# A change to a kernel

A Trainium2 kernel in raw Bass. Each change is traced through the code before it is run; then its result is given, and at the end why.

## The inputs

From the reference program:

~~~python
kernel_name = 'mk_adj_resnorm_d2_adj_r2_546a28'
_drawn_inputs = setup_inputs
def setup_inputs(seed: int=0):
    np.random.seed(seed)
    _w = jnp.asarray
    def _rec_inputs():
        import jax
        import jax.numpy as jnp
        _gk = jax.random.key(seed)
        x = -0.0004776 + 1.001 * jax.random.normal(jax.random.fold_in(_gk, 1), (1354, 512), jnp.float32)
        _a = jax.random.bernoulli(jax.random.fold_in(_gk, 2), 0.00295421, (1354, 1354))
        _a = jnp.logical_or(_a, jnp.eye(1354, dtype=bool))
        _af = _a.astype(jnp.float32)
        adj = _af
        return (x, adj)
    x, adj = _rec_inputs()
    def _L0_gnn_setup():
        import jax, jax.numpy as jnp
        import numpy as np
        N, H, E, HEADS = (1500, 512, 10000, 8)
        DK = H // HEADS
        key = jax.random.key(seed)
        k1, k2, k3, k4 = jax.random.split(key, 4)
        inst_feature = jax.random.normal(k1, (N, H), dtype=jnp.float32)
        rel_pair_index = jax.random.randint(k2, (E, 2), 0, N, dtype=jnp.int64)
        agg = jnp.zeros((N, N), dtype=jnp.float32)
        agg = agg.at[rel_pair_index[:, 0], rel_pair_index[:, 1]].set(1.0)
        agg = agg.at[jnp.arange(N), jnp.arange(N)].set(1.0)
        std = float(np.sqrt(2.0 / (H + DK)))
        Wq = jax.random.normal(k3, (H, H), dtype=jnp.float32) * std
        Wk = jax.random.normal(k4, (H, H), dtype=jnp.float32) * std
        bq = jnp.zeros((H,), dtype=jnp.float32)
        bk = jnp.zeros((H,), dtype=jnp.float32)
        return {'inst_feature': inst_feature, 'aggregator_matrix': agg, 'rel_pair_index': rel_pair_index, 'Wq': Wq, 'bq': bq, 'Wk': Wk, 'bk': bk}
    _L0_gnn_all = _L0_gnn_setup()
    _L0_gnn_in = {k: v for k, v in _L0_gnn_all.items() if k in ('rel_pair_index', 'Wq', 'bq', 'Wk', 'bk')}
    del _L0_gnn_all
    def _L1_gnn_setup():
        import jax, jax.numpy as jnp
        import numpy as np
        N = 4096
        IN_FEATURES = 512
        OUT_FEATURES = 512
        key = jax.random.key(seed)
        k_x, k_adj, k_w, k_b = jax.random.split(key, 4)
        x = jax.random.normal(k_x, (N, IN_FEATURES), dtype=jnp.float32)
        adj = jax.random.uniform(k_adj, (N, N), dtype=jnp.float32)
        stdv = 1.0 / np.sqrt(OUT_FEATURES)
        weight = jax.random.uniform(k_w, (IN_FEATURES, OUT_FEATURES), dtype=jnp.float32, minval=-stdv, maxval=stdv)
        bias = jax.random.uniform(k_b, (OUT_FEATURES,), dtype=jnp.float32, minval=-stdv, maxval=stdv)
        return {'x': x, 'adj': adj, 'weight': weight, 'bias': bias}
    _L1_gnn_all = _L1_gnn_setup()
    _L1_gnn_in = {k: v for k, v in _L1_gnn_all.items() if k in ('weight', 'bias')}
    del _L1_gnn_all
    return {'x': x, 'adj': adj, 'L0_gnn_rel_pair_index': _L0_gnn_in['rel_pair_index'], 'L0_gnn_Wq': _L0_gnn_in['Wq'], 'L0_gnn_bq': _L0_gnn_in['bq'], 'L0_gnn_Wk': _L0_gnn_in['Wk'], 'L0_gnn_bk': _L0_gnn_in['bk'], 'L1_gnn_weight': _L1_gnn_in['weight'], 'L1_gnn_bias': _L1_gnn_in['bias']}
def setup_inputs(seed=0):
    import zlib
    import numpy as np
    out = dict(_drawn_inputs(seed))
    spreads = {'L0_gnn_bq': (0.0, 2.0), 'L0_gnn_bk': (0.0, 2.0)}
    factors = {'L0_gnn_Wq': 40.394, 'L0_gnn_Wk': 46.139, 'L1_gnn_bias': 3.95}
    for name, (base, spread) in spreads.items():
        noise = np.random.default_rng([zlib.crc32(name.encode()), seed]).standard_normal(out[name].shape)
        drawn = base * np.exp(spread * noise) if base else spread * noise
        out[name] = jnp.asarray(drawn.astype(out[name].dtype))
    for name, factor in factors.items():
        out[name] = (out[name] * factor).astype(out[name].dtype)
    return out
~~~

## The kernel

This version passes the check below. Parts that the changes do not touch are left out, as marked.

~~~python
import numpy as np
import concourse.bass as bass
from concourse import mybir
from contextlib import ExitStack
N = 1354
H = 512
E = 10000
HEADS = 8
DK = H // HEADS
P = 128
T = (N + P - 1) // P
LAST = N - (T - 1) * P
NP = T * P
KF = H // P
EP = P
# ... lines 16 to 22 stand in the diff
HOT_PARTS = 3
# ... lines 24 to 31 stand in the diff
SPANS = [(0, 512), (512, 1024), (1024, N)]
UNITS = KF * len(SPANS)
HALF = H // 2
# ... lines 35 to 40 left out
XS = 64.0
WS = 256.0
WQS = 16.0
TINY = float(np.float32(1e-7))
A0 = float(np.float32(np.exp(-1e-7)))
EPS = 1e-5
FAR = 4096.0
GONE = -1e30
def resnorm_graph(nc, x, adj, pairs, pairs_left, b_qk, w1, b1, adj_t, adj_cols, wq_t, wk_t, adj_diag, out):
# ... lines 50 to 53 left out
    with ExitStack() as ctx:
        def sb(name, shape, dt=f32):
            return ctx.enter_context(nc.sbuf_tensor(name, shape, dt))
        def sem(name):
            return ctx.enter_context(nc.semaphore(name))
# ... lines 59 to 63 left out
        adj_flat = adj.rearrange("i (j o) -> (i j) o", o=1)
# ... lines 65 to 70 left out
        w1_raw = flat_stage[:, 0:KF * H].rearrange("p (k o) -> p k o", k=KF)
        col_rows = flat_stage[0:BIAS_ROW, KF * H:KF * H + N]
        counts = sb("counts", [P, T, 2])
        wraw = sb("wraw", [P, 3 * KF * H])
        wT = sb("wT", [P, 2, KF, H])
        whl = sb("whl", [P, 2, KF, H], f16)
# ... lines 77 to 81 left out
        two_c0, neg_c0, gain, inv, eps_row, diag_bit, power, aii_all = (co[:, n, :] for n in range(8))
# ... lines 83 to 87 left out
        folded = sb("folded", [P, P], i16)
        fold_in = sb("fold_in", [P, 2, P], i16)
        table = sb("table", [P, P], f16)
# ... lines 91 to 94 left out
        ones16 = sb("ones16", [P, P], f16)
        below16 = sb("below16", [P, P], f16)
        slot_of = sb("slot_of", [P, P], f16)
        slot_no = sb("slot_no", [P, P, TOP], f16)
        earlier = sb("earlier", [P, SLOTS])
# ... lines 100 to 112 left out
        ed_idx = sb("ed_idx", [P, EC], i32)
        ed_key = sb("ed_key", [P, EC])
        ed_adj = sb("ed_adj", [P, LOOKED])
        ed_bit = sb("ed_bit", [P, EC], i32)
        ed_word = sb("ed_word", [P, LEFT], i32)
        ed_junk = sb("ed_junk", [P, EC])
        ed_cand = sb("ed_cand", [P, EC])
        hot = sb("hot", [P, LEFT * EP], f16)
# ... lines 121 to 128 left out
        top_key = sb("top_key", [P, TOP])
        top_i = sb("top_i", [P, 4, TOP], i32)
        found = sb("found", [P, TOP])
        top3 = sb("top3", [P, TOP, 3], f16)
# ... lines 133 to 135 left out
        seen = sb("seen", [P, TOP])
        total = sb("total", [P, 1])
        pos = sb("pos", [P, 3, TOP])
# ... lines 139 to 144 left out
        at = 0
# ... lines 146 to 150 left out
        xsub, xobj, spread, same, keq, vsame, small = map(take, (H, H, H, P, SLOTS, P, 80))
# ... lines 152 to 158 left out
        bias_row = raw[0:1, 3 * KF * H - 2 * H:3 * KF * H - H]
        bias_hl = raw[0:1, 3 * KF * H - H:3 * KF * H].bitcast(f16).rearrange("p (a h) -> p a h", a=2)
# ... lines 161 to 175 left out
        acc = [ctx.enter_context(nc.psum_tensor(f"acc{i}", [P, 512], f32)) for i in range(5)]
        WORD, PRE, TOT, MANY, CMP = 0, EC, EC + TOP, EC + 2 * TOP, EC + 2 * TOP + 4
        edges_loaded, left_loaded, w1_loaded, wq_loaded, wk_loaded, bias_loaded = map(sem, ("edges_loaded", "left_loaded", "w1_loaded", "wq_loaded", "wk_loaded", "bias_loaded"))
        x_loaded = [sem(f"x_loaded{i}") for i in range(4)]
        adj_loaded = [sem(f"adj_loaded{i}") for i in range(RING)]
        diag_loaded, counts_stored, idx_ready, edges_looked_up = map(sem, ("diag_loaded", "counts_stored", "idx_ready", "edges_looked_up"))
        row_stored, col_stored, row_spread, col_spread = map(sem, ("row_stored", "col_stored", "row_spread", "col_spread"))
        y_stored = [sem(f"y_stored{i}") for i in range(YS)]
        pad_zeroed, consts, slot_consts, late_consts, bit_eye_ready = map(sem, ("pad_zeroed", "consts", "slot_consts", "late_consts", "bit_eye_ready"))
        dve_step, pool_step, edges_split = map(sem, ("dve_step", "pool_step", "edges_split"))
        x_hi, x_lo, w1_hi, w1_lo = map(sem, ("x_hi", "x_lo", "w1_hi", "w1_lo"))
        first_cast, adj_cast, words_done, words_folded, table_ready = map(sem, ("first_cast", "adj_cast", "words_done", "words_folded", "table_ready"))
        first_loaded = [sem(f"first_loaded{i}") for i in range(len(FIRST_PARTS))]
        hot_ready, looked, picked, selected = map(sem, ("hot_ready", "looked", "picked", "selected"))
        sums_done, coefs_ready = map(sem, ("sums_done", "coefs_ready"))
# ... lines 191 to 193 left out
        top_ready, top_found, flags_ready, numbered, onehot_ready, compacted = map(sem, ("top_ready", "top_found", "flags_ready", "numbered", "onehot_ready", "compacted"))
# ... lines 195 to 203 left out
        bias_row_loaded, bias_split, biased, ones_laid, out_done, z_ready, z_moments, z_root = map(sem, ("bias_row_loaded", "bias_split", "biased", "ones_laid", "out_done", "z_ready", "z_moments", "z_root"))
# ... lines 205 to 227 left out
        def general_sp(sp):
# ... lines 229 to 235 left out
            sp.wait_ge(map_marked, 16 * EC)
# ... lines 237 to 241 left out
        def general_pool(pool):
            pool.wait_ge(map_idx_ready, 1)
            pool.wait_ge(map_zeroed, 16 * T)
            for c in range(EC):
                nc.gpsimd.indirect_dma_start(
                    out=live_flat, out_offset=bass.IndirectOffsetOnAxis(ap=ed_idx[0:EP, c:c + 1], axis=0),
                    in_=ones[0:EP, 0:1], in_offset=None, bounds_check=N * N - 1, oob_is_err=False).then_inc(map_marked, 16)
                pool.wait_ge(map_marked, 16 * (c + 1))
            pool.wait_ge(turn, FINISHED)
        def general_pe(pe):
            mm = nc.tensor.matmul
# ... lines 253 to 333 left out
        def general_dve(dve):
# ... lines 335 to 338 left out
            def step(ins):
                nonlocal k
                k += 1
                ins.then_inc(general_step, 1)
                dve.wait_ge(general_step, base + k)
# ... lines 344 to 348 left out
            V.tensor_copy(ed_idx[0:EP], pos_all).then_inc(map_idx_ready, 1)
# ... lines 350 to 353 left out
            with dve.Fori(0, T) as t:
                at = KEYS + t * KEY_TURNS
                dve.wait_ge(turn, at)
                V.tensor_copy(d_x, x32[:, bass.ds(t, 1), :].rearrange("p o h -> p (o h)")).then_inc(turn, 1)
            s = d_s
            with dve.Fori(0, T) as t:
# ... lines 360 to 409 left out
                V.tensor_copy(x_sb[:, bass.ds(t, 1), :].rearrange("p o h -> p (o h)"), d_x1).then_inc(turn, 1)
# ... lines 411 to 418 left out
            V.memset(mix[:, :, :, N:NP], 0.0).then_inc(turn, 1)
# ... lines 420 to 444 left out
        def _(sp):
# ... lines 446 to 454 left out
            sp.dma_start(x_sb[64:LAST, T - 1, :], x[(T - 1) * P + 64:N, :]).then_inc(x_loaded[3], 16)
            def load_adj(t):
                if t >= RING + 2:
                    sp.wait_ge(adj_cast, t - RING - 1)
                elif t >= RING:
                    sp.wait_ge(first_cast, len(FIRST_PARTS))
                sp.dma_start(stage[:, t % RING, :], adj_t[t]).then_inc(adj_loaded[t % RING], 16)
            load_adj(2)
            sp.wait_ge(edges_split, 2)
            sp.dma_start(row_dram.rearrange("(c p) -> c p", c=LEFT), row16[:]).then_inc(row_stored, 16)
            sp.dma_start(col_dram.rearrange("(c p) -> c p", c=LEFT), col8[:]).then_inc(col_stored, 16)
# ... lines 466 to 476 stand in the diff
            sp.wait_ge(adj_cast, T - 2)
            sp.dma_start(w1_raw, w1.rearrange("(k p) o -> p k o", p=P)).then_inc(w1_loaded, 16)
            sp.dma_start(wT[:, 0], wq_t.rearrange("(k p) o -> p k o", p=P)).then_inc(wq_loaded, 16)
            sp.dma_start(wT[:, 1], wk_t.rearrange("(k p) o -> p k o", p=P)).then_inc(wk_loaded, 16)
            sp.wait_ge(bias_split, 2)
            sp.dma_start(stackR[BIAS_ROW:BIAS_ROW + 1, :, :], bias_hl[:, :, :]).then_inc(biased, 16)
# ... lines 483 to 494 left out
        def _(pool):
            nc.gpsimd.memset(x_sb[64:P, T - 1, :], 0.0).then_inc(pad_zeroed, 1)
            pool.wait_ge(pad_zeroed, 1)
            nc.gpsimd.memset(eps[:], EPS).then_inc(consts, 1)
            nc.gpsimd.memset(ones16[:], 1.0).then_inc(pool_step, 1)
# ... lines 500 to 502 left out
            nc.gpsimd.affine_select(out=ident16[:], in_=ones16[:], compare_op=ALU.is_equal, fill=0.0,
                                    base=0, pattern=[[-1, P]], channel_multiplier=1).then_inc(consts, 1)
            for k in range(T):
                nc.gpsimd.memset(power[:, k:k + 1], float(2 ** k)).then_inc(consts, 1)
# ... lines 507 to 509 left out
            nc.gpsimd.affine_select(out=ident[:], in_=ident[:], compare_op=ALU.not_equal, fill=1.0,
                                    base=0, pattern=[[-1, P]], channel_multiplier=1).then_inc(slot_consts, 1)
            nc.gpsimd.affine_select(out=below16[:], in_=ones16[:], compare_op=ALU.is_gt, fill=0.0,
                                    base=0, pattern=[[1, P]], channel_multiplier=-1).then_inc(slot_consts, 1)
            nc.gpsimd.iota(slot_of[:].rearrange("p (a b) -> p a b", a=2), pattern=[[0, 2], [1, SLOTS]], base=0, channel_multiplier=0,
                           allow_small_or_imprecise_dtypes=True).then_inc(slot_consts, 1)
            pool.wait_ge(idx_ready, 1)
            for c in range(LOOKED):
# ... lines 518 to 525 stand in the diff
                nc.gpsimd.affine_select(out=part, in_=part, compare_op=ALU.is_gt, fill=0.0,
                                        base=0, pattern=[[-1, SLOTS]], channel_multiplier=1).then_inc(late_consts, 1)
            pool.wait_ge(late_consts, 3)
# ... lines 529 to 539 stand in the diff
                in_offset=bass.IndirectOffsetOnAxis(ap=slot_i[:, 1:2], axis=0)).then_inc(xobj_in, 16)
            nc.gpsimd.indirect_dma_start(
                out=xsub, out_offset=None, in_=x,
                in_offset=bass.IndirectOffsetOnAxis(ap=slot_i[:, 0:1], axis=0)).then_inc(xsub_in, 16)
# ... lines 544 to 546 left out
            nc.gpsimd.indirect_dma_start(
                out=gsub, out_offset=None, in_=sums_dram,
                in_offset=bass.IndirectOffsetOnAxis(ap=slot_i[:, 0:1], axis=0)).then_inc(gsub_in, 16)
            pool.wait_ge(adj_cast, T - 2)
            nc.gpsimd.indirect_dma_start(
                out=col_rows, out_offset=None, in_=adj_cols,
                in_offset=bass.IndirectOffsetOnAxis(ap=slot_i[0:BIAS_ROW, 0:1], axis=0)).then_inc(cols_in, 16)
# ... lines 554 to 556 left out
            nc.gpsimd.tensor_copy(stackL[0:BIAS_ROW, 0:N], col_rows).then_inc(cols_laid, 1)
# ... lines 558 to 561 left out
        def _(act):
# ... lines 563 to 573 left out
            def high_x(g):
                act.wait_ge(x_loaded[g], 16 if g < 3 else 48)
                for t in range(*FIRST_PARTS[g]):
                    nc.scalar.mul(xs[:, 0, t, :], x_sb[:, t, :], XS).then_inc(x_hi, 1)
# ... lines 578 to 582 left out
            for k in range(T):
                nc.scalar.mul(bit_eye[:, k, 0:P], ident16[:], float(2 ** k)).then_inc(bit_eye_ready, 1)
# ... lines 585 to 589 left out
            for i in range(T):
                act.wait_ge(moments_ready, i + 1)
                act.wait_ge(coefs_ready, i + 1)
                root(st[:, i % 2], eps_row[:, i:i + 1]).then_inc(root_ready, 1)
# ... lines 594 to 596 left out
                if i == T - 1:
                    act.dma_start(sums_dram.rearrange("(t p) c -> p t c", p=P)[:, :, H:GW], counts[:, :, :]).then_inc(counts_stored, 16)
# ... lines 599 to 602 left out
                nc.scalar.mul(x1s[:, 0, i, :], x_sb[:, i, :], XS).then_inc(x1_hi, 1)
            def mix_high(u):
# ... lines 605 to 614 stand in the diff
            for b in range(2):
# ... lines 616 to 626 stand in the diff
            act.wait_ge(bias_loaded, 16)
            for k in range(KF):
                last = nc.scalar.activation(kT_slots[:, k * SLOTS:(k + 1) * SLOTS], tr[2][:, k * SLOTS:(k + 1) * SLOTS],
# ... lines 630 to 635 stand in the diff
            nc.scalar.activation(table_loader[:, 2:3], eps[:], ACT.Sqrt)
# ... lines 637 to 653 stand in the diff
            for t in range(T):
                act.wait_ge(z_moments, t + 1)
# ... lines 656 to 663 left out
        def _(dve):
            steps = 0
            def step(ins):
                nonlocal steps
                steps += 1
                ins.then_inc(dve_step, 1)
                dve.wait_ge(dve_step, steps)
# ... lines 671 to 674 left out
            step(V.tensor_scalar(o2, e, 0.0, float(N), ALU.is_lt, ALU.mult))
# ... lines 676 to 682 left out
            V.tensor_copy(ed_idx[0:EP], lin).then_inc(idx_ready, 1)
# ... lines 684 to 688 left out
            def split_left():
# ... lines 690 to 694 left out
                step(V.tensor_scalar(left_n, left_n, P - 1, None, ALU.bitwise_and))
                V.tensor_copy(row16[:], left_n[:, :, 0]).then_inc(edges_split, 1)
                V.tensor_copy(col8[:], left_n[:, :, 1]).then_inc(edges_split, 1)
            def edge_bits():
                whole, block_no = ed_n[0:EP, LOOKED:EC], ed_block[0:EP, LOOKED:EC]
                step(V.tensor_copy(whole, e[:, LOOKED:EC, 1]))
                step(V.tensor_scalar(block_no, whole, 7, 15, ALU.logical_shift_right, ALU.bitwise_and))
                step(V.tensor_scalar(block_no, block_no, 127, 1 << 23, ALU.add, ALU.mult))
                step(V.tensor_copy(ed_bit[0:EP, LOOKED:EC], block_no.bitcast(f32)))
            def split_x(t):
                dve.wait_ge(x_hi, t + 1)
                V.scalar_tensor_tensor(xs[:, 1, t, :], x_sb[:, t, :], XS, xs[:, 0, t, :],
                                       ALU.mult, ALU.subtract).then_inc(x_lo, 1)
            def fold(i):
                bank, new = tr[i % 2], fold_in[:, i % 2, :]
                dve.wait_ge(words_done, i + 1)
                V.tensor_copy(counts[:, i, 0:1], bank[:, P:P + 1]).then_inc(dve_step, 1)
                (V.scalar_tensor_tensor(folded[:] if i == 0 else new, ident16[:], diag_bit[:, i:i + 1], bank[:, 0:P], ALU.mult, ALU.add)
                 ).then_inc(words_folded, 1)
                if i:
                    dve.wait_ge(words_folded, i + 1)
# ... lines 716 to 728 stand in the diff
            def scale_shift(s):
                step(V.reciprocal(s[:, 8:9], s[:, 10:11]))
                return V.tensor_scalar(s[:, 9:10], s[:, 6:7], -1.0, s[:, 8:9], ALU.mult, ALU.mult)
            def hot_part(n):
                a, b = LEFT * EP * n // HOT_PARTS, LEFT * EP * (n + 1) // HOT_PARTS
                dve.wait_ge(row_spread, 16)
                V.tensor_scalar(hot[:, a:b], hot[:, a:b], row_no[:, 0:1], None, ALU.is_equal).then_inc(hot_ready, 1)
            def pick(n):
# ... lines 737 to 739 left out
                V.scalar_tensor_tensor(hot[:, part], cols[:, part], row_no[:, 0:1], bank[:, 0:part.stop - part.start],
                                       ALU.is_equal, ALU.mult).then_inc(picked, 1)
            def mix_low(u):
                i, j = SPANS[u // KF]
                dve.wait_ge(mix_hi, u + 1)
                V.scalar_tensor_tensor(mix[:, 1, u % KF, i:j], mix_bank(u)[:, 0:j - i], 1.0 / XS, mix[:, 0, u % KF, i:j],
                                       ALU.mult, ALU.subtract).then_inc(mix_lo, 1)
# ... lines 747 to 749 left out
            step(V.tensor_copy(counts[:, :, 1], aii_all))
            step(V.tensor_scalar(neg_c0, aii_all, XS, -XS / A0, ALU.mult, ALU.add))
            step(V.tensor_scalar(two_c0, neg_c0, -2.0, None, ALU.mult))
            step(V.scalar_tensor_tensor(diag_bit, aii_all, -1.0, power, ALU.mult, ALU.mult))
            split_left()
            for t in range(T):
# ... lines 756 to 762 stand in the diff
                dve.wait_ge(sums_done, i + 1)
                dve.wait_ge(coefs_ready, i + 1)
# ... lines 765 to 767 left out
                V.scalar_tensor_tensor(y4(i), sum_bank(i)[:, :], gain[:, i:i + 1], x_sb[:, i, :],
# ... lines 769 to 775 left out
                scale_shift(st[:, i % 2]).then_inc(stats_ready, 1)
            def low_x1(i):
# ... lines 778 to 840 stand in the diff
            step(V.tensor_scalar(pos[0:EP, 2], flag[0:EP], -FAR, FAR, ALU.mult, ALU.add))
            dve.wait_ge(numbered, 1)
            tot = acc[3][:, TOT:TOT + TOP]
            step(V.tensor_tensor_scan(seen[:], ones[:, 0:TOP], tot, 0.0, ALU.mult, ALU.add))
            step(V.tensor_tensor(pos[:, 0], seen[:], tot, ALU.subtract))
            step(V.tensor_tensor(pos[:, 1], pos[:, 0], acc[3][:, PRE:PRE + TOP], ALU.add))
            step(V.tensor_tensor(pos16[0:EP], pos[0:EP, 1], pos[0:EP, 2], ALU.add))
            V.tensor_tensor(onehot[0:EP].rearrange("p (f c) -> p f c", f=P), pos16[0:EP].unsqueeze(1).broadcast_to([EP, P, TOP]),
                            slot_no[0:EP], ALU.is_equal).then_inc(onehot_ready, 1)
            dve.wait_ge(compacted, 1)
            step(V.tensor_copy(slot[:, 0:3], acc[3][:, CMP:CMP + 3]))
            V.tensor_copy(slot_i[:], slot[:, 0:2]).then_inc(slot_idx_ready, 1)
            step(V.scalar_tensor_tensor(total[:], acc[3][:, MANY:MANY + 1], 2.0 * SLOTS, seen[:, TOP - 1:TOP], ALU.mult, ALU.add))
            V.tensor_scalar(count_i[:], total[:], float(E), None, ALU.min).then_inc(count_ready, 1)
            step(V.tensor_scalar(fits, total[:], float(SLOTS), None, ALU.is_le))
# ... lines 856 to 860 left out
            step(V.tensor_scalar(spread[0:64, 0:64], eye, sub[0:64], None, ALU.mult))
            step(V.tensor_scalar(spread[0:64, 64:128], eye, sub[0:64], None, ALU.mult))
# ... lines 863 to 869 stand in the diff
            step(V.tensor_scalar(same, tr[0][:, 0:P], sub, None, ALU.is_equal))
            V.tensor_scalar(keq, tr[0][:, P:P + SLOTS], key, None, ALU.is_equal).then_inc(same_ready, 1)
# ... lines 872 to 877 left out
                                        op0=ALU.mult, op1=ALU.max, accum_out=dup_key))
            step(V.scalar_tensor_tensor(rep, dup_row, 0.0, valid, ALU.is_equal, ALU.mult))
# ... lines 880 to 890 stand in the diff
            for k in range(KF):
                last = V.scalar_tensor_tensor(qk[:, k], tr[1][:, k * SLOTS:(k + 1) * SLOTS].unsqueeze(1).broadcast_to([P, 2, SLOTS]),
                                              bias_q[:, k:k + 1],
# ... lines 894 to 899 stand in the diff
            dve.wait_ge(dots_done, 1)
            step(V.tensor_scalar(sc, tr[2][:, 0:HEADS], 1.0 / (XS * WQS * np.sqrt(DK)), keep, ALU.mult, ALU.mult))
            step(V.tensor_scalar(sc, sc, gone, None, ALU.add))
            V.tensor_tensor(spread[0:64].rearrange("p (h g) -> p h g", h=HEADS), eye.unsqueeze(1).broadcast_to([64, HEADS, SLOTS]),
                            sc[0:64].unsqueeze(2).broadcast_to([64, HEADS, SLOTS]), ALU.mult).then_inc(scores_ready, 1)
            step(V.tensor_scalar(keq, same[:, 0:SLOTS], -1.0, -GONE, ALU.add, ALU.mult))
            V.memset(score[:, :, SLOTS:SLOTS + 1], 0.0).then_inc(dve_step, 1)
# ... lines 907 to 919 stand in the diff
            plain, off = slot[:, 7:8], slot[:, 9:10]
            step(V.tensor_tensor(off, gsub[:, H:H + 1], aii, ALU.subtract))
            step(V.tensor_tensor(plain, off, tr[2][:, HEADS:HEADS + 1], ALU.subtract))
# ... lines 923 to 939 left out
            step(V.tensor_tensor(share8, share8, z.unsqueeze(2).broadcast_to([P, HEADS, 3]), ALU.mult))
# ... lines 941 to 944 left out
            step(V.tensor_tensor(vv, cdw[:, 2:3], cdw[:, 0:1], ALU.subtract))
# ... lines 946 to 949 left out
            step(V.scalar_tensor_tensor(n[:, 1:2], cdw[:, 1:2], 1.0, n[:, 0:1], ALU.add, ALU.subtract))
            step(V.tensor_scalar(n[:, 2:3], both, cdw[:, 0:1], 1.0 / A0, ALU.mult, ALU.mult))
            step(V.tensor_tensor(n[:, 3:4], n[:, 1:2], n[:, 2:3], ALU.subtract))
            step(V.tensor_scalar(q, xsub, n[:, 3:4], None, ALU.mult))
            step(V.scalar_tensor_tensor(q, gsub[:, 0:H], n[:, 2:3], q, ALU.mult, ALU.add))
            mix_low(7)
# ... lines 956 to 961 stand in the diff
            dve.wait_ge(slot_root, 2)
            step(scale_shift(norm_b))
# ... lines 964 to 971 stand in the diff
            V.scalar_tensor_tensor(stackR[64:P, 1, :], dx1[64:P, :], WS, stackR[64:P, 0, :], ALU.mult, ALU.subtract).then_inc(right_lo, 1)
# ... lines 973 to 979 stand in the diff
            def finish_stats(t):
                dve.wait_ge(z_root, t + 1)
                scale_shift(st[:, t % 2]).then_inc(z_stats, 1)
            for t in range(T - 1):
# ... lines 984 to 986 left out
                V.scalar_tensor_tensor(y4(t), out_bank(t)[:, :], 1.0 / WS, x_sb[:, OUT_ORDER[t], :], ALU.mult, ALU.add).then_inc(z_ready, 1)
# ... lines 988 to 995 left out
            for n, (a, b) in enumerate(LAST_PARTS):
                part = y4(t)[:, a:b]
                dve.wait_ge(out_done, T + n)
                V.scalar_tensor_tensor(part, last_bank(n)[:, 0:b - a], 1.0 / WS, x_sb[:, OUT_ORDER[t], a:b],
# ... lines 1000 to 1002 left out
                if n == 0:
                    ins.then_inc(dve_step, 1)
# ... lines 1005 to 1014 left out
        def _(pe):
            mm = nc.tensor.matmul
# ... lines 1017 to 1035 left out
            def look(n):
                part = edge_slice(n)
                if n == 0:
                    pe.wait_ge(words_folded, T)
                    pe.wait_ge(table_ready, 1)
                pe.wait_ge(hot_ready, -(-part.stop * HOT_PARTS // (LEFT * EP)))
                if n >= 2:
                    pe.wait_ge(picked, n - 1)
                mm(tr[n % 2][:, 0:part.stop - part.start], table[:], hot[:, part], start=True, stop=True).then_inc(looked, 1)
# ... lines 1045 to 1047 left out
            for g, (a, b) in enumerate(FIRST_PARTS):
# ... lines 1049 to 1054 left out
                    for i in range(2):
                        sum_neighbours(i, (k,), (0,))
                for k in ks:
# ... lines 1058 to 1063 stand in the diff
                if i >= 3:
                    pe.wait_ge(y_ready, i - 2)
                looks = LOOKS_IN.get(i, ())
                for n, (a, b) in enumerate(zip(LOOK_AT, LOOK_AT[1:] + (T,))):
# ... lines 1068 to 1073 stand in the diff
                    f = u % KF
                    if k == 0 and 2 <= u < 4:
                        pe.wait_ge(y_ready, T - 3 + u)
                    elif k == 0 and u >= 4:
                        pe.wait_ge(mix_lo, u - 3)
                    if u == 0:
                        pe.wait_ge(x1_lo, k + 1)
                    for half in range(2):
                        ins = mm(mix_bank(u)[:, 0:j - i], x1s[0:width[k], half, k, f * P:(f + 1) * P], adjT[0:width[k], k, i:j],
# ... lines 1083 to 1121 stand in the diff
                    for k in range(KF):
                        for m, (w, a) in enumerate(((hi, 0), (hi, 1), (lo, 0))):
                            last = mm(bank[:, o * SLOTS:(o + 1) * SLOTS], w[:, k, o * P:(o + 1) * P],
                                      rows_T[:, a, k * SLOTS:(k + 1) * SLOTS], start=(k == 0 and m == 0), stop=(k == KF - 1 and m == 2))
                return last
            pe.wait_ge(xoT_ready, 1)
            pe.wait_ge(wqk_lo_ready, 2)
# ... lines 1129 to 1152 stand in the diff
                for n, (a, b) in enumerate(((0, 0), (0, 1), (1, 0))):
# ... lines 1154 to 1160 stand in the diff
                    for m, (a, b) in enumerate(((0, 0), (0, 1), (1, 0))):
                        last = mm(bank, mix[:, a, k, t * P:(t + 1) * P], whl[:, b, k, columns], start=(k == 0 and m == 0), stop=False)
                return last
            for n in range(EARLY):
                last = weigh(out_bank(n)[:, :], n, slice(0, H))
            last.then_inc(early_read, 1)
            with overflow(pe):
                for n in range(EARLY):
                    mm(out_bank(n)[:, :], ones16[:], whl[:, 0, 0, :], start=False, stop=True)
                general_pe(pe)
                for n in range(EARLY):
                    weigh(out_bank(n)[:, :], n, slice(0, H))
            def correct(bank, n, columns):
# ... lines 1174 to 1180 left out
                for half in range(2):
                    last = mm(bank, stackL[:, t * P:(t + 1) * P], stackR[:, half, columns], start=False, stop=(half == 1))
# ... lines 1183 to 1230 left out
~~~

## The check

Each version is built for the chip and then run in the instruction-level simulator with its race detector on. The run must end, and the outputs must be finite and agree with the reference within bounds. A version can fail by a data race, a semaphore race, a deadlock, NaN or inf, wrong values, a read of memory that it has not written, or a refusal by the build. The simulator fills memory that was never written with NaN and refuses most reads of bytes that still belong to an earlier tile. The race detector takes semaphore waits and drains, with what follows from them, as order. Queue order serves between TensorE's matmuls and transposes, except in the row-tile case below; on another engine it does not order a compute instruction's write after an earlier compute instruction's read, whatever the distance. It also counts as data races, when nothing orders them, two engines on one PSUM bank and 32-partition quadrant, reads included; two matmuls from different row tiles of one tiling mode into one bank and quadrant; and two Pool instructions in which different Q7 cores both read or both write the same 16 partitions, the cores being counted from each operand's start partition. A wait on an engine's compute instruction covers its earlier compute instructions. Most reads of SBUF or PSUM bytes last written under another tensor's name are refused, padding included.

## Change 1, to the kernel above

~~~diff
--- before.py
+++ after.py
@@ -16,7 +16,7 @@
 EC = -(-E // EP)
 SLOTS = 64
 TOP = 8
-LOOKED = 44
+LOOKED = 47
 LEFT = EC - LOOKED
 EB = 4
 LOOKS = (LEFT + EB - 1) // EB
@@ -24,8 +24,8 @@
 FIRST_PARTS = ((0, 3), (3, 6), (6, 9), (9, T))
 WORDS_BEFORE = {2: (2,), 3: (3,), 4: (4,), 5: (5, 6), 6: (7, 8), 7: (9, 10)}
 CASTS_AFTER = {0: (4,), 1: (5,), 2: (6,), 3: (7, 8), 4: (9,), 5: (10,)}
-LOOKS_IN = {8: (0, 1, 2), 9: (3, 4, 5), 10: (6, 7, 8)}
-LOOK_AT = (0, 4, 8)
+LOOKS_IN = {8: (0, 1, 2, 3), 9: (4, 5, 6, 7)}
+LOOK_AT = (0, 3, 6, 9)
 MIX_ORDER = [(u, k) for u in range(2) for k in range(T - 1)] + [(u, T - 1) for u in range(2)] + [(u, k) for u in range(2, 12) for k in range(T)]
 OUT_ORDER = (*range(T - 3), T - 1, T - 3, T - 2)
 BIAS_ROW = SLOTS - 1
@@ -466,11 +466,13 @@
             load_adj(3)
             load_adj(4)
             load_adj(5)
+            load_adj(6)
             sp.wait_ge(row_stored, 16)
             sp.dma_start(hot[:, :], row_dram.partition_broadcast(P)).then_inc(row_spread, 16)
+            load_adj(7)
             sp.wait_ge(col_stored, 16)
             sp.dma_start(cols[:, :], col_dram.partition_broadcast(P)).then_inc(col_spread, 16)
-            for t in range(6, T):
+            for t in range(8, T):
                 load_adj(t)
             sp.dma_start(bias_row[:, :], b1.rearrange("(o h) -> o h", o=1)).then_inc(bias_row_loaded, 16)
             sp.dma_start(bias_col[:, :, :], b_qk).then_inc(bias_loaded, 16)
@@ -518,8 +520,12 @@
                 nc.gpsimd.indirect_dma_start(
                     out=ed_adj[0:EP, c:c + 1], out_offset=None, in_=adj_flat,
                     in_offset=bass.IndirectOffsetOnAxis(ap=ed_idx[0:EP, c:c + 1], axis=0)).then_inc(edges_looked_up, 16)
+            pool.wait_ge(top_ready, 1)
+            for c in range(TOP):
+                nc.gpsimd.indirect_dma_start(
+                    out=found[0:EP, c:c + 1], out_offset=None, in_=adj_flat,
+                    in_offset=bass.IndirectOffsetOnAxis(ap=top_i[0:EP, 3, c:c + 1], axis=0)).then_inc(top_found, 16)
             nc.gpsimd.memset(earlier[:], 1.0).then_inc(late_consts, 1)
-            pool.wait_ge(edges_looked_up, 16 * LOOKED)
             for half in range(2):
                 pool.wait_ge(late_consts, 1 + half)
                 part = earlier[64 * half:64 * half + 64, :]
@@ -529,11 +535,6 @@
             nc.gpsimd.iota(col_no[:], pattern=[[1, NP]], base=0, channel_multiplier=0,
                            allow_small_or_imprecise_dtypes=True).then_inc(late_consts, 1)
             nc.gpsimd.memset(stackL[0:64, :], 1.0).then_inc(ones_laid, 1)
-            pool.wait_ge(top_ready, 1)
-            for c in range(TOP):
-                nc.gpsimd.indirect_dma_start(
-                    out=found[0:EP, c:c + 1], out_offset=None, in_=adj_flat,
-                    in_offset=bass.IndirectOffsetOnAxis(ap=top_i[0:EP, 3, c:c + 1], axis=0)).then_inc(top_found, 16)
             pool.wait_ge(slot_idx_ready, 1)
             nc.gpsimd.indirect_dma_start(
                 out=xobj, out_offset=None, in_=x,
@@ -605,10 +606,6 @@
                 i, j = SPANS[u // KF]
                 act.wait_ge(mix_done, u + 1)
                 nc.scalar.mul(mix[:, 0, u % KF, i:j], mix_bank(u)[:, 0:j - i], 1.0 / XS).then_inc(mix_hi, 1)
-            act.wait_ge(w1_loaded, 16)
-            nc.scalar.mul(whl[:, 0], w1_raw, WS).then_inc(w1_hi, 1)
-            act.wait_ge(bias_row_loaded, 16)
-            nc.scalar.mul(bias_hl[:, 0], bias_row[:, :], WS).then_inc(bias_split, 1)
             act.wait_ge(picked, LOOKS)
             act.wait_ge(wq_loaded, 16)
             nc.scalar.mul(wqk_hi[0], wT[:, 0], WQS).then_inc(wqk_hi_ready, 1)
@@ -616,11 +613,16 @@
                 act.wait_ge(y_stored[b], 16 * len(range(b, T, YS)))
             act.wait_ge(wk_loaded, 16)
             nc.scalar.mul(wqk_hi[1], wT[:, 1], WQS).then_inc(wqk_hi_ready, 1)
-            for u in range(5):
+            act.wait_ge(bias_row_loaded, 16)
+            nc.scalar.mul(bias_hl[:, 0], bias_row[:, :], WS).then_inc(bias_split, 1)
+            for u in range(3):
+                mix_high(u)
+            act.wait_ge(w1_loaded, 16)
+            nc.scalar.mul(whl[:, 0], w1_raw, WS).then_inc(w1_hi, 1)
+            for u in range(3, 5):
                 mix_high(u)
             act.wait_ge(xobj_T, 1)
             nc.scalar.mul(xoT[:, 0], tr[2][:, 0:KF * SLOTS], XS).then_inc(xoT_hi, 1)
-            mix_high(5)
             act.wait_ge(xsub_T, 1)
             nc.scalar.mul(xsT[:, 0], tr[1][:, 0:KF * SLOTS], XS).then_inc(xsT_hi, 1)
             act.wait_ge(k_done, 1)
@@ -630,6 +632,7 @@
                                             ACT.Identity, bias=bias_col[:, 1, k:k + 1], scale=1.0 / (XS * WQS))
             last.then_inc(keys_ready, 1)
             nc.scalar.activation(table_loader[:, 1:2], eps[:], ACT.Exp)
+            mix_high(5)
             mix_high(6)
             act.wait_ge(exps_in, 1)
             nc.scalar.activation(score, score, ACT.Exp).then_inc(exps_done, 1)
@@ -637,17 +640,17 @@
             act.wait_ge(slot_moments, 1)
             root(st[:, 0], eps[:]).then_inc(slot_root, 1)
             mix_high(7)
+            mix_high(8)
             act.wait_ge(slot_moments, 2)
             root(st[:, 1], eps[:]).then_inc(slot_root, 1)
-            mix_high(8)
             mix_high(9)
+            mix_high(10)
             act.wait_ge(change_T, 1)
             nc.scalar.mul(dT[:, 0, :], tr[0][:, 0:KF * SLOTS], XS).then_inc(dT_hi, 1)
             act.wait_ge(change_ready, 1)
             nc.scalar.mul(stackR[64:P, 0, :], dx1[64:P, :], WS).then_inc(right_hi, 1)
             act.wait_ge(dS_done, 1)
             nc.scalar.mul(stackR[0:BIAS_ROW, 0, :], tr[2][0:BIAS_ROW, :], 1.0 / XS).then_inc(right_hi, 1)
-            mix_high(10)
             mix_high(11)
             with overflow(act):
                 general_act(act)
@@ -716,13 +719,14 @@
                     V.tensor_tensor(folded[:], folded[:], new, ALU.bitwise_or).then_inc(dve_step, 1)
                 nonlocal steps
                 steps += 2 if i else 1
-            def coefs(t):
+            def coefs(ts):
                 dve.wait_ge(dve_step, steps)
-                col = slice(t, t + 1)
-                step(V.scalar_tensor_tensor(gain[:, col], counts[:, t, 0:1], XS, two_c0[:, col], ALU.mult, ALU.add))
+                col = slice(ts[0], ts[-1] + 1)
+                step(V.scalar_tensor_tensor(gain[:, col], counts[:, col, 0], XS, two_c0[:, col], ALU.mult, ALU.add))
                 step(V.reciprocal(gain[:, col], gain[:, col]))
-                step(V.tensor_scalar(inv[:, col], gain[:, col], neg_c0[:, col], 1.0, ALU.mult, ALU.add))
-                V.scalar_tensor_tensor(eps_row[:, col], inv[:, col], EPS, inv[:, col], ALU.mult, ALU.mult).then_inc(coefs_ready, 1)
+                step(V.tensor_tensor(inv[:, col], gain[:, col], neg_c0[:, col], ALU.mult))
+                step(V.tensor_scalar(inv[:, col], inv[:, col], 1.0, None, ALU.add))
+                V.scalar_tensor_tensor(eps_row[:, col], inv[:, col], EPS, inv[:, col], ALU.mult, ALU.mult).then_inc(coefs_ready, len(ts))
             def moments(s, v):
                 step(V.bn_stats(s[:, 0:6], v))
                 return V.bn_aggr(s[:, 6:8], s[:, 0:6])
@@ -756,7 +760,7 @@
                 split_x(t)
             for t in range(2):
                 fold(t)
-                coefs(t)
+            coefs((0, 1))
             edge_keys()
             edge_bits()
             def add_sums(i):
@@ -778,63 +782,68 @@
                 dve.wait_ge(x1_hi, i + 1)
                 V.scalar_tensor_tensor(x1s[:, 1, i, :], x_sb[:, i, :], XS, x1s[:, 0, i, :],
                                        ALU.mult, ALU.subtract).then_inc(x1_lo, 1)
+            word, bit, cand, ekey = ed_word[0:EP], ed_bit[0:EP, LOOKED:EC], ed_cand[0:EP], ed_key[0:EP]
+            best, ti, got = top_key[0:EP], top_i[0:EP], found[0:EP]
+            def left_candidates():
+                dve.wait_ge(selected, 1)
+                step(V.tensor_copy(word, acc[3][0:EP, WORD:WORD + LEFT]))
+                step(V.tensor_tensor(word, word, bit, ALU.bitwise_and))
+                step(V.scalar_tensor_tensor(cand[:, LOOKED:EC], word, 0.0, ekey[:, LOOKED:EC], ALU.is_gt, ALU.mult))
+            def top_candidates():
+                nonlocal steps
+                dve.wait_ge(edges_looked_up, 16 * LOOKED)
+                step(V.scalar_tensor_tensor(cand[:, 0:LOOKED], ed_adj[0:EP], 1.0, ekey[:, 0:LOOKED], ALU.is_equal, ALU.mult))
+                step(V.max(best, cand))
+                step(V.tensor_copy(ti[:, 0], best))
+                step(V.tensor_scalar(ti[:, 1], ti[:, 0], 11, None, ALU.logical_shift_right))
+                step(V.tensor_scalar(ti[:, 2], ti[:, 0], 2047, None, ALU.bitwise_and))
+                V.tensor_copy(top3[0:EP, :, 0], ti[:, 1]).then_inc(dve_step, 1)
+                V.tensor_scalar(top3[0:EP, :, 1], ti[:, 2], -1.0, None, ALU.add).then_inc(dve_step, 1)
+                V.memset(top3[0:EP, :, 2], 1.0).then_inc(dve_step, 1)
+                steps += 3
+                step(V.scalar_tensor_tensor(pos[0:EP, 0], ti[:, 1], float(N), ti[:, 2], ALU.mult, ALU.add))
+                V.tensor_scalar(ti[:, 3], pos[0:EP, 0], -1.0, 0.0, ALU.add, ALU.max).then_inc(top_ready, 1)
             for i in range(T):
+                if i == T - 1:
+                    left_candidates()
                 add_sums(i)
                 for t in WORDS_BEFORE.get(i + 1, ()):
                     fold(t)
-                    coefs(t)
+                if i == 6:
+                    dve.wait_ge(dve_step, steps)
+                    V.tensor_copy(table[:], folded[:]).then_inc(table_ready, 1)
+                if i + 1 in WORDS_BEFORE:
+                    coefs(WORDS_BEFORE[i + 1])
                 looks = LOOKS_IN.get(i + 1, ())
                 for n in looks[:1]:
                     pick(n)
                 scale_shift_of(i)
+                if i == T - 1:
+                    top_candidates()
                 for n in looks[1:2]:
                     pick(n)
                 if i >= 1:
                     low_x1(i - 1)
                 for n in looks[2:]:
                     pick(n)
-                if 3 <= i < 3 + HOT_PARTS:
-                    hot_part(i - 3)
-                if i == 6:
-                    dve.wait_ge(dve_step, steps)
-                    V.tensor_copy(table[:], folded[:]).then_inc(table_ready, 1)
-                    dve.wait_ge(slot_consts, 3)
-                    step(V.tensor_copy(slot_no[:, :, :], slot_of[:, :].unsqueeze(2).broadcast_to([P, P, TOP])))
-            word, bit, cand, ekey = ed_word[0:EP], ed_bit[0:EP, LOOKED:EC], ed_cand[0:EP], ed_key[0:EP]
-            best, ti, got = top_key[0:EP], top_i[0:EP], found[0:EP]
-            dve.wait_ge(selected, 1)
-            step(V.tensor_copy(word, acc[3][0:EP, WORD:WORD + LEFT]))
-            step(V.tensor_tensor(word, word, bit, ALU.bitwise_and))
-            step(V.scalar_tensor_tensor(cand[:, LOOKED:EC], word, 0.0, ekey[:, LOOKED:EC], ALU.is_gt, ALU.mult))
-            dve.wait_ge(edges_looked_up, 16 * LOOKED)
-            step(V.scalar_tensor_tensor(cand[:, 0:LOOKED], ed_adj[0:EP], 1.0, ekey[:, 0:LOOKED], ALU.is_equal, ALU.mult))
-            step(V.max(best, cand))
-            step(V.tensor_copy(ti[:, 0], best))
-            step(V.tensor_scalar(ti[:, 1], ti[:, 0], 11, None, ALU.logical_shift_right))
-            step(V.tensor_scalar(ti[:, 2], ti[:, 0], 2047, None, ALU.bitwise_and))
-            V.tensor_copy(top3[0:EP, :, 0], ti[:, 1]).then_inc(dve_step, 1)
-            V.tensor_scalar(top3[0:EP, :, 1], ti[:, 2], -1.0, None, ALU.add).then_inc(dve_step, 1)
-            V.memset(top3[0:EP, :, 2], 1.0).then_inc(dve_step, 1)
-            steps += 3
-            step(V.scalar_tensor_tensor(pos[0:EP, 0], ti[:, 1], float(N), ti[:, 2], ALU.mult, ALU.add))
-            V.tensor_scalar(ti[:, 3], pos[0:EP, 0], -1.0, 0.0, ALU.add, ALU.max).then_inc(top_ready, 1)
+                if 4 <= i < 4 + HOT_PARTS:
+                    hot_part(i - 4)
             low_x1(T - 1)
             V.memset(mix[:, :, :, N:NP], 0.0)
             step(V.scalar_tensor_tensor(ed_junk[0:EP], cand, 0.0, ones[0:EP, 0:EC], ALU.is_gt, ALU.mult, accum_out=many[0:EP]))
             step(V.tensor_scalar(many16[0:EP], many[0:EP], float(TOP), None, ALU.is_gt))
             step(V.tensor_scalar(pos[0:EP, 2], best, 0.0, None, ALU.is_gt))
-            mix_low(0)
-            dve.wait_ge(w1_hi, 1)
-            V.scalar_tensor_tensor(whl[:, 1], w1_raw, WS, whl[:, 0], ALU.mult, ALU.subtract).then_inc(w1_lo, 1)
-            dve.wait_ge(bias_split, 1)
-            V.scalar_tensor_tensor(bias_hl[:, 1], bias_row[:, :], WS, bias_hl[:, 0], ALU.mult, ALU.subtract).then_inc(bias_split, 1)
             for n in range(2):
                 dve.wait_ge(wqk_hi_ready, n + 1)
                 V.scalar_tensor_tensor(wqk_lo[n], wT[:, n], WQS, wqk_hi[n], ALU.mult, ALU.subtract).then_inc(wqk_lo_ready, 1)
-                mix_low(n + 1)
+                mix_low(n)
+            dve.wait_ge(slot_consts, 3)
+            step(V.tensor_copy(slot_no[:, :, :], slot_of[:, :].unsqueeze(2).broadcast_to([P, P, TOP])))
             dve.wait_ge(bias_loaded, 16)
             step(V.tensor_scalar(bias_q[:, :], bias_col[:, 0, :], XS * WQS, None, ALU.mult))
-            mix_low(3)
+            mix_low(2)
+            dve.wait_ge(bias_split, 1)
+            V.scalar_tensor_tensor(bias_hl[:, 1], bias_row[:, :], WS, bias_hl[:, 0], ALU.mult, ALU.subtract).then_inc(bias_split, 1)
             dve.wait_ge(top_found, 16 * TOP)
             V.scalar_tensor_tensor(flag[0:EP], got, 1.0, pos[0:EP, 2], ALU.is_equal, ALU.mult).then_inc(flags_ready, 1)
             dve.wait_ge(flags_ready, 1)
@@ -863,7 +872,7 @@
             V.tensor_scalar(spread[0:64, 128:192], eye, key[0:64], None, ALU.mult).then_inc(spread_ready, 1)
             dve.wait_ge(late_consts, 4)
             V.tensor_scalar(stackL[64:P, :], col_no[64:P, :], sub[64:P], None, ALU.is_equal).then_inc(low_ready, 1)
-            mix_low(4)
+            mix_low(3)
             V.tensor_scalar(head_of[:, 0:1], row_no[:, 0:1], float(DK), None, ALU.is_lt)
             V.tensor_scalar(head_of[:, 1:2], row_no[:, 0:1], float(DK), None, ALU.is_ge)
             dve.wait_ge(subs_spread, 1)
@@ -880,11 +889,13 @@
             step(V.tensor_tensor(rep, rep, fits, ALU.mult))
             step(V.scalar_tensor_tensor(keep, dup_key, 0.0, valid, ALU.is_equal, ALU.mult))
             dve.wait_ge(xobj_T, 1)
+            mix_low(4)
             dve.wait_ge(xoT_hi, 1)
             V.scalar_tensor_tensor(xoT[:, 1], tr[2][:, 0:KF * SLOTS], XS, xoT[:, 0], ALU.mult, ALU.subtract).then_inc(xoT_ready, 1)
-            mix_low(5)
             dve.wait_ge(xsT_hi, 1)
             V.scalar_tensor_tensor(xsT[:, 1], tr[1][:, 0:KF * SLOTS], XS, xsT[:, 0], ALU.mult, ALU.subtract).then_inc(xsT_ready, 1)
+            dve.wait_ge(w1_hi, 1)
+            V.scalar_tensor_tensor(whl[:, 1], w1_raw, WS, whl[:, 0], ALU.mult, ALU.subtract).then_inc(w1_lo, 1)
             dve.wait_ge(q_done, 1)
             dve.wait_ge(keys_ready, 1)
             dve.wait_ge(biased, 16)
@@ -894,6 +905,7 @@
                                               kT_slots[:, k * SLOTS:(k + 1) * SLOTS].unsqueeze(1).broadcast_to([P, 2, SLOTS]),
                                               ALU.add, ALU.mult)
             last.then_inc(qk_read, 1)
+            mix_low(5)
             sc = small[:, 4:12]
             gone = slot[:, 6:7]
             step(V.tensor_scalar(gone, keep, -1.0, -GONE, ALU.add, ALU.mult))
@@ -907,13 +919,13 @@
             V.memset(score[:, :, SLOTS + 1:SLOTS + 2], TINY).then_inc(dve_step, 1)
             steps += 2
             step(V.tensor_copy(score[:, :, SLOTS + 2], sc))
-            mix_low(6)
             dve.wait_ge(scores_spread, 1)
             step(V.tensor_tensor(score[:, :, 0:SLOTS], tr[1][:, :].rearrange("p (h g) -> p h g", h=HEADS),
                                  keq.unsqueeze(1).broadcast_to([P, HEADS, SLOTS]), ALU.add))
             top = small[:, 16:24]
             step(V.reduce_max(top, score[:, :, 0:SLOTS + 2], AX.X))
             V.tensor_tensor(score, score, top.unsqueeze(2).broadcast_to([P, HEADS, EXTRA]), ALU.subtract).then_inc(exps_in, 1)
+            mix_low(6)
             dve.wait_ge(gsub_in, 16)
             dve.wait_ge(live_done, 1)
             aii = gsub[:, H + 1:H + 2]
@@ -956,6 +968,7 @@
             dve.wait_ge(mixed, 1)
             step(V.tensor_tensor(q, q, tr[2][:, :], ALU.add))
             moments(norm_b, q).then_inc(slot_moments, 1)
+            mix_low(8)
             dve.wait_ge(slot_root, 1)
             step(scale_shift(norm_a))
             step(V.tensor_scalar(kk, kk, norm_a[:, 8:9], norm_a[:, 9:10], ALU.mult, ALU.add))
@@ -964,8 +977,8 @@
             step(V.tensor_scalar(q, q, norm_b[:, 8:9], norm_b[:, 9:10], ALU.mult, ALU.add))
             step(V.tensor_tensor(dx1, q, kk, ALU.subtract))
             V.tensor_scalar(dx1, dx1, rep, None, ALU.mult).then_inc(change_ready, 1)
-            mix_low(8)
             mix_low(9)
+            mix_low(10)
             dve.wait_ge(dT_hi, 1)
             V.scalar_tensor_tensor(dT[:, 1, :], tr[0][:, 0:KF * SLOTS], XS, dT[:, 0, :], ALU.mult, ALU.subtract).then_inc(dT_lo, 1)
             dve.wait_ge(right_hi, 1)
@@ -973,7 +986,6 @@
             dve.wait_ge(right_hi, 2)
             V.scalar_tensor_tensor(stackR[0:BIAS_ROW, 1, :], tr[2][0:BIAS_ROW, :], 1.0 / XS, stackR[0:BIAS_ROW, 0, :],
                                    ALU.mult, ALU.subtract).then_inc(right_lo, 1)
-            mix_low(10)
             mix_low(11)
             with overflow(dve):
                 general_dve(dve)
@@ -1058,6 +1070,12 @@
                     pe.wait_ge(x_lo, k + 1)
                     for i in range(2):
                         sum_neighbours(i, (k,), (1,))
+            def select(n):
+                pe.wait_ge(picked, n + 1)
+                for c in range(n * EB, min((n + 1) * EB, LEFT)):
+                    last = mm(acc[3][0:EP, WORD + c:WORD + c + 1], hot[:, c * EP:(c + 1) * EP], ones16[:, 0:1], start=True, stop=True)
+                if n == LOOKS - 1:
+                    last.then_inc(selected, 1)
             for i in range(2, T):
                 for t in WORDS_BEFORE.get(i, ()):
                     all_words(t)
@@ -1068,6 +1086,9 @@
                     if looks:
                         look(looks[n])
                     sum_neighbours(i, range(a, b), range(2))
+                    if i == T - 1 and n == 1:
+                        for c in range(LOOKS):
+                            select(c)
             def mix_rows(first, last):
                 for u, k in MIX_ORDER[first:last]:
                     i, j = SPANS[u // KF]
@@ -1083,39 +1104,30 @@
                                  start=(k == 0 and half == 0), stop=(k == T - 1 and half == 1))
                     if k == T - 1:
                         ins.then_inc(mix_done, 1)
-            def select(n):
-                pe.wait_ge(picked, n + 1)
-                for c in range(n * EB, min((n + 1) * EB, LEFT)):
-                    last = mm(acc[3][0:EP, WORD + c:WORD + c + 1], hot[:, c * EP:(c + 1) * EP], ones16[:, 0:1], start=True, stop=True)
-                if n == LOOKS - 1:
-                    last.then_inc(selected, 1)
-            mix_rows(0, 6)
-            for n in range(LOOKS):
-                select(n)
-            mix_rows(6, 46)
+            mix_rows(0, 43)
             pe.wait_ge(flags_ready, 1)
             mm(acc[3][:, PRE:PRE + TOP], below16[0:EP, :], flag[0:EP, :], start=True, stop=True)
             mm(acc[3][:, MANY:MANY + 1], ones16[0:EP, :], many16[0:EP, :], start=True, stop=True)
             mm(acc[3][:, TOT:TOT + TOP], ones16[0:EP, :], flag[0:EP, :], start=True, stop=True).then_inc(numbered, 1)
-            mix_rows(46, 52)
+            mix_rows(43, 49)
             pe.wait_ge(onehot_ready, 1)
             for c in range(TOP):
                 last = mm(acc[3][:, CMP:CMP + 3], onehot[0:EP, c:P * TOP:TOP], top3[0:EP, c, :], start=(c == 0), stop=(c == TOP - 1))
             last.then_inc(compacted, 1)
-            mix_rows(52, 57)
+            mix_rows(49, 55)
             pe.wait_ge(spread_ready, 1)
             mm(tr[0][:, 0:192], ones[0:64, :], spread[0:64, 0:192], start=True, stop=True).then_inc(subs_spread, 1)
-            mix_rows(57, 63)
+            mix_rows(55, 61)
             pe.wait_ge(xobj_in, 16)
             for k in range(KF):
                 last = nc.tensor.transpose(tr[2][:, k * SLOTS:(k + 1) * SLOTS], xobj[0:64, k * P:(k + 1) * P], ident[0:64, 0:64])
             last.then_inc(xobj_T, 1)
-            mix_rows(63, 66)
+            mix_rows(61, 64)
             pe.wait_ge(xsub_in, 16)
             for k in range(KF):
                 last = nc.tensor.transpose(tr[1][:, k * SLOTS:(k + 1) * SLOTS], xsub[0:64, k * P:(k + 1) * P], ident[0:64, 0:64])
             last.then_inc(xsub_T, 1)
-            mix_rows(66, 69)
+            mix_rows(64, 67)
             def project(bank, n, rows_T):
                 hi, lo = wqk_hi[n], wqk_lo[n]
                 for o in range(KF):
@@ -1129,24 +1141,24 @@
             project(tr[2], 1, xoT).then_inc(k_done, 1)
             pe.wait_ge(xsT_ready, 1)
             project(tr[1], 0, xsT).then_inc(q_done, 1)
-            mix_rows(69, 76)
+            mix_rows(67, 72)
             pe.wait_ge(qk_read, 1)
             for k in range(KF):
                 last = mm(tr[2][:, 2 * k:2 * k + 2], qk[:, k].rearrange("p two g -> p (two g)"), head_of, start=True, stop=True)
             last.then_inc(dots_done, 1)
-            mix_rows(76, 79)
+            mix_rows(72, 77)
             pe.wait_ge(scores_ready, 1)
             mm(tr[1][:, :], ones[0:64, :], spread[0:64, :], start=True, stop=True).then_inc(scores_spread, 1)
             mm(tr[2][:, HEADS:HEADS + 1], same[0:64, :], small[0:64, 3:4], start=True, stop=True).then_inc(live_done, 1)
-            mix_rows(79, 99)
+            mix_rows(77, 100)
             pe.wait_ge(shares_ready, 1)
             mm(tr[2][:, :], vsame[0:64, :], xobj[0:64, :], start=True, stop=True).then_inc(mixed, 1)
-            mix_rows(99, 121)
+            mix_rows(100, 126)
             pe.wait_ge(change_ready, 1)
             for k in range(KF):
                 last = nc.tensor.transpose(tr[0][:, k * SLOTS:(k + 1) * SLOTS], dx1[0:64, k * P:(k + 1) * P], ident[0:64, 0:64])
             last.then_inc(change_T, 1)
-            mix_rows(121, 126)
+            mix_rows(126, 131)
             pe.wait_ge(dT_lo, 1)
             pe.wait_ge(w1_lo, 1)
             for k in range(KF):
@@ -1154,7 +1166,7 @@
                     last = mm(tr[2][0:64, :], dT[:, a, k * SLOTS:(k + 1) * SLOTS], whl[:, b, k, :],
                               start=(k == 0 and n == 0), stop=(k == KF - 1 and n == 2))
             last.then_inc(dS_done, 1)
-            mix_rows(126, UNITS * T)
+            mix_rows(131, UNITS * T)
             def weigh(bank, n, columns):
                 t = OUT_ORDER[n]
                 for k in range(KF):
~~~

### Trace

1. Hunks in order.
- `LOOKED` 44→47: sizes of `ed_adj`, `ed_word`, `hot`.
- `LOOKS_IN`, `LOOK_AT`: four looks in PE trips 8 and 9.
- SP: `load_adj(6)`, `load_adj(7)` move ahead of the `hot` and `cols` spreads.
- Pool: `found` gathers move up; the `edges_looked_up` wait goes.
- ACT: `whl[:, 0]`, `bias_hl[:, 0]` and the `mix_high` calls move.
- DVE `coefs` takes a tuple and increments `coefs_ready` by `len(ts)`.
- DVE loop: candidate code, `table` copy, `hot_part`, `slot_no`, `w1_lo`, bias low part, `mix_low` calls move.
- PE: `select` (`acc[3]`) moves into trip 10; new `mix_rows` cuts.

2. Counts. EC = 79, LEFT = 32, LOOKS = 8, and `LOOKS_IN` holds 0..7. The `hot` parts end at 1365, 2730, 4096. Look 0 (stop 512) waits `hot_ready` 1, look 2 (1536) waits 2, look 4 (2560) waits 2, look 5 (3072) and look 7 (4096) wait 3. Each value covers its slice. Start 1365 is a whole f16 element. The four `LOOK_AT` ranges are 0-2, 3-5, 6-8, 9-10, so every k is summed once. `hot` shrinks to 8192 bytes; views laid over it, if any, are in lines left out.

3. Look against pick. DVE trips 4, 5, 6 run `hot_part`; trip 6 gives `table_ready`. PE trip 8: looks 0, 1, then look 2 waits `picked` 1 and look 3 waits 2. DVE trip 7 picks 0..3 after `add_sums(7)`, which needs only PE trip 7. `add_sums(8)` needs PE trip 8, whose largest need is `picked` 2. Look 4 into `tr[0]` waits `picked` 3, which is pick 2, the last reader. Look 7 into `tr[1]` waits 6, pick 5. No cycle, no shared bank.

4. `select` in trip 10. It waits `picked` up to 8, reached in DVE trip 8. `left_candidates` waits `selected` at the top of DVE trip 10; PE enters trip 10 on `y_ready` 8. Can `acc[3]` be a live sum bank? `sum_bank` is left out. The printed waits `y_ready, T - 3 + u` for u = 2, 3 hand the banks of sums 9 and 10 to the mix rotation. `acc[3]` carries PRE, TOT and CMP for DVE during that rotation, so it is neither. Each select matmul has `start=True, stop=True` on its own column; the Trainium skill, "PSUM — Partial Sum Buffer", says that flag clears written-bits in that bank only and leaves data. The PRE matmuls wait `flags_ready`, which follows the `word` copy.

5. The looks left trip 10, and their `picked` waits with them. `mix_rows(0, 43)` now stands behind `picked` 8, that is pick 7, after `add_sums(8)`. The bank of sum 8 is therefore free before u = 0.

6. `coefs`. Increments: 2, then 1, 1, 1 (trips 1-3), then 2, 2, 2 (trips 4-6), total 11. `add_sums(2)` needs 3, given in trip 1; `add_sums(10)` needs 11. One engine's compute increments land in order, so a wait for 1 is met by the first increment alone. The Trainium skill, "Trainium Kernel Development and Optimization", lists compute increments of 1; whether a build refuses 2 it does not say, so this stays an open risk. `counts[:, col, 0]` is [P, len] with step 2 and matches `gain[:, col]`. `gain * neg_c0` then `+ 1.0` equals the old `inv`, each under `step`.

7. Folds without `coefs` between them. `fold(6)` updates `folded` after `dve.wait_ge(words_folded, i + 1)`, a wait on a later DVE instruction than the OR of `fold(5)`, so that OR is covered. `fold(7)` rewrites `fold_in[:, 1]`, last read in `fold(5)`; `coefs((5, 6))` opens with `dve.wait_ge(dve_step, steps)`. The `table` copy has the same wait after `fold(10)`.

8. Pool. `top_ready` is incremented after `dve.wait_ge(edges_looked_up, 16 * LOOKED)` = 752, the full count, so the removed wait is implied. `earlier`, `col_no` and `stackL[0:64]` are written later than before. `late_consts` 4 is waited after `spread_ready`, and Pool needs nothing beyond `top_ready` to reach it.

9. SP. `RING` is left out. `load_adj(7)` waits `adj_cast` t − RING − 1, at most the cast of block 4 for RING = 3, which `CASTS_AFTER` places after trip 0. `row_spread` is first needed in trip 4.

10. Mix chain. u ≥ 2 starts at index 22 + 11(u − 2) and waits `mix_lo` u − 3 from u = 4.
- 0-42 finish u0..u2. `flags_ready` follows `mix_low(2)`, and ACT gives `mix_high(0..2)` after `wqk_hi[1]` and the bias split.
- u4 (44) needs 1, u5 (55) needs 2, u6 (66) needs 3: all given before `flags_ready`.
- `xoT_ready` follows `mix_low(4)`; u4 ends at 54, before the `xobj` transposes.
- `qk_read` needs `w1_hi`, `keys_ready`, `biased`; none waits on a later PE index in the printed lines.
- u7 (77), u8 (88), u9 (99) need 4, 5, 6; `mix_low(5)` precedes `scores_ready`, and u5 ended at 65.
- `mix_low(6)` follows `exps_in`; u6 ended at 76. `mix_high(8)` needs index 98, before `shares_ready`.
- u10 (110) needs 7, u11 (121) needs 8; `mix_low(7)` precedes the wait on `mixed`.
- `mix_high(10)` needs 120, before `change_T`. `mix_high(11)` follows `dS_done` and index 131.
Every wait is met.

11. Banks in that chain. Each `mix_low(u)` waits `mix_hi` u + 1, and from u = 4 PE waits `mix_lo` u − 3 before it writes the bank again, so ACT and DVE never share a mix bank at once. `tr[2]` and `tr[1]` keep `xoT_hi`, `xsT_hi`, `xoT_ready`, `xsT_ready`. The early `weigh` stands behind `dT_lo`, now after `mix_low(10)`, one unit more than before. `whl` is read after `pe.wait_ge(w1_lo, 1)`, itself after `w1_hi`.

12. The moved `slot_consts` wait. It still precedes `onehot_ready` and `flags_ready`, covering `slot_of`, `below16`, `ident`. The `ed_junk` instruction reads `ones` and now comes before that wait. The writer of `ones` is left out, so this is not decided here. `w1_raw` is read later; the one printed neighbour, `col_rows`, starts at column 2048, past its end.

13. No printed line yields a race, a cycle or a changed value. The riskiest new access is `select` writing `acc[3]` inside trip 10, closed by `pe.wait_ge(picked, n + 1)` and `dve.wait_ge(selected, 1)`. What remains is possible only: the increment of 2 on `coefs_ready`, and the unseen writer of `ones`. The version is expected to pass.

Verdict before the run: it passes the check (chance of passing: 76 in 100).

### Result

The version failed with a data race.

~~~text
RaceCondition: Serialization hazard (Pool instruction with Q7 core 4 reading SBUF partitions 64-79 then Pool instruction with Q7 core 0 reading SBUF partitions 64-79): the earlier instruction completes at semaphore $167 >= 128 and engine Pool has only waited for $167 >= 0 when the current instruction issues; two Q7 cores both reading, or both writing, the same 16 SBUF partitions at the same time can corrupt data and hang the Pool engine (seen on trn2 hardware). Make the Pool engine wait for the earlier instruction's completion before it issues the current one.
Earlier instruction:
I-392 :  PL DMACopy out=[dt.float32@found_set+7:[[8, 128], [1, 1]]] in=[dt.float32@in_adj_set:[[1, 1833316], [1, 1]], dt.int32@top_i_set+31:[[32, 128], [1, 1]], R[Pool_last_index_390]] queue=qPoolDynamic mode=Copy oob_is_err=True cce_op=AluOpType.bypass single_packet=False ant_dge_precooked=False  update:S[top_found]+=16
Current instruction:
I-397 :  PL TensorScalarAffineSelect wait:S[late_consts]>=2 out=[dt.float32@earlier_set+4096:[[64, 64], [1, 64]]] in=[R[Pool_zero], dt.float32@earlier_set+4096:[[64, 64], [1, 64]]] base=0 pattern=[[-1, 64]] channel_multiplier=1 compare_op=AluOpType.is_gt fill_value=nan  update:S[late_consts]++1
~~~

## Trying a fix

The message sets the eighth `found` gather (I-392, `top_found` 128) against the second-half `affine_select` on `earlier` (I-397). The gather reads `top_i` on all 128 partitions, so Q7 core 4 reads 64-79. The select starts at partition 64 and cores are counted from there, so core 0 reads 64-79. Pool has waited for 0 of `top_found`. The change moved the gathers ahead of the selects. Step 8 judged only the removed `edges_looked_up` wait: `top_ready` does imply those 47 gathers, but it precedes the eight new ones and cannot cover them. This repair is to supply a Pool wait for all 16 * TOP = 128 before the select of half 1. Placed before the loop, it keeps the early gathers. The later printed Pool operands start at partition 0 and follow `late_consts` 3.

~~~diff
--- before.py
+++ after.py
@@ -527,4 +527,5 @@
                     in_offset=bass.IndirectOffsetOnAxis(ap=top_i[0:EP, 3, c:c + 1], axis=0)).then_inc(top_found, 16)
             nc.gpsimd.memset(earlier[:], 1.0).then_inc(late_consts, 1)
+            pool.wait_ge(top_found, 16 * TOP)
             for half in range(2):
                 pool.wait_ge(late_consts, 1 + half)
~~~

The wait stands after all eight gathers are issued, and their increments sum to exactly 128, so it completes without help from another engine and adds no cycle. Both selects then follow every `found` gather. The 47 `edges_looked_up` gathers are ordered through DVE and `top_ready`; if the Q7 check wanted a direct wait, they would be reported next. An access hidden by this early stop, such as the unseen writer of `ones` or the increment of 2, is the other risk. Chance of passing: 82 in 100.

The patched version passed the check.

The pass confirms that no Q7 overlap remains among the `found` gathers and the selects. It also agrees with order through `top_ready` serving for the `ed_adj` gathers. This is a cure on Pool; the patched version was not run on a chip. It gives up the overlap of the gathers with both selects, the `col_no` iota and the `stackL` memset; the Pool work after `pool.wait_ge(slot_idx_ready, 1)` followed the gathers already, since DVE waits for `top_found` before it gives that semaphore. The half 0 select starts at partition 0 and needs no such wait, so one ahead of half 1 alone would serve.

## Why change 1 failed

The deciding rule is in the check's description and the message: two unordered Pool instructions must not both read, or both write, the same 16 partitions from different Q7 cores, even in different tensors. Before the change, `pool.wait_ge(edges_looked_up, 16 * LOOKED)` stood ahead of the selects, and the `found` gathers came after `pool.wait_ge(late_consts, 3)`. The message reports corruption or a hang of Pool as seen on trn2 hardware.

The trace in hindsight. Step 8 went wrong by omission: "so the removed wait is implied" holds for the `ed_adj` gathers, and the run of the patched version agrees with that. The step never examined the `found` gathers, which stand between that point and the selects. It took the later writing of `earlier`, `col_no` and `stackL[0:64]` as the only effect and checked data flow and deadlock alone.

The printed code showed the fault: `part = earlier[64 * half:64 * half + 64, :]` has another start partition for half = 1 than `top_i[0:EP, 3, c:c + 1]`, with no wait on `top_found` between them.

Step 13, "No printed line yields a race", is false for that reason. The counts in steps 2, 3, 6 and 10 hold on recount. The two open risks, the increment of 2 on `coefs_ready` and the read of `ones`, both remain in the patched version, and the check passed with them.

To carry over. When Pool instructions are reordered in raw Bass, list the start partition of every SBUF operand, the index operands of indirect DMAs included. Where two instructions both read, or both write, the same 16 partitions through different Q7 cores, find the completion wait that orders them, on Pool itself or through another engine, or an explicit Pool drain between them; a wait that covers earlier gathers does not cover gathers issued after it.
